# Windowed multi-head attention, then attention over tree-routed leaf network outputs

A Trainium2 kernel in raw Bass, and a series of changes to it. Each change is traced through the code, then its result is given.

The printed work is mostly `window_attention`, which runs each batch as two units of eight heads, 64 steps per unit, with the middle batches in a `Fori` loop. The four compute engines walk the same steps: the tensor engine writes scores, window scores and weighted values into PSUM, the scalar engine takes exponentials, the vector engine keeps row maxima, weights and totals, and Pool splits operands and scales the result into `att`. Side jobs listed in `JOBS` (projections, transposes, value and output products) pass one at a time, all but `d0` through `p_job`, spaced four steps apart. `late` yields the previous units' heads at fixed lags, so the stages of one head are spread over later steps. Semaphore counts computed from the unit, head and job index order most hand-overs between engines and DMAs.

## The inputs

The reference program's inputs, by name, type and shape:

~~~text
L0_attn_x: float32 [8, 1024, 256]
L0_attn_Wq: float32 [256, 256]
L0_attn_Wk: float32 [256, 256]
L0_attn_Wv: float32 [256, 256]
L0_attn_Wo: float32 [256, 256]
L0_ffn_q_node_w: float32 [15, 256]
L0_ffn_q_node_b: float32 [15]
L0_ffn_q_w1: float32 [16, 256, 64]
L0_ffn_q_b1: float32 [16, 64]
L0_ffn_q_w2: float32 [16, 64, 256]
L0_ffn_q_b2: float32 [16, 256]
L0_ffn_k_node_w: float32 [15, 256]
L0_ffn_k_node_b: float32 [15]
L0_ffn_k_w1: float32 [16, 256, 64]
L0_ffn_k_b1: float32 [16, 64]
L0_ffn_k_w2: float32 [16, 64, 256]
L0_ffn_k_b2: float32 [16, 256]
L0_ffn_v_node_w: float32 [15, 256]
L0_ffn_v_node_b: float32 [15]
L0_ffn_v_w1: float32 [16, 256, 64]
L0_ffn_v_b1: float32 [16, 64]
L0_ffn_v_w2: float32 [16, 64, 256]
L0_ffn_v_b2: float32 [16, 256]
~~~

## The kernel

This version passes the check below. Parts that the changes do not touch are left out, as marked.

~~~python
from contextlib import ExitStack
import concourse.bass as bass
from concourse import mybir
from concourse.alu_op_type import AluOpType as ALU
ACT = mybir.ActivationFunctionType
F32 = mybir.dt.float32
F32R = mybir.dt.float32r
BF16 = mybir.dt.bfloat16
P = 128
LN_EPS = 1e-5
B, S, C = 8, 1024, 256
HEADS, DH = 16, 16
WIN = 64
HALO = WIN // 2
QT = S // P
NBLK = S // WIN
GH = 8
DV = DH + 1
XPAD = HALO + S + (P - HALO)
VT = XPAD // P
KPAD = HALO + S + HALO
STEPS = GH * QT
SPLIT_ROWS = 6 * DH
ROWS = SPLIT_ROWS + 3
JOBS = {
    0: ["m", "V0", "V1", "T0", "T1", "q0", "q1", "k0", "k1", "d0", "V2", "V3", "V4", "S0", "X0", "X1"],
    1: ["m", "X2", "X3", "T0", "T1", "q0", "q1", "k0", "k1", "d0", "O0", "O1", "O2", "O3"],
}
PROJ = "qkd"
WIN_LAG, PAIR_LAG = 9, 19
EXP_LAGS = 10, 11, 12, 13
WEIGHT_LAGS = 13, 14
PV_LAGS = 15, 16
STACK_INC = 16 * 6
def present(kind, b, g):
    u = 2 * b + g
    return {
        "m": 1 <= u <= 2 * B,
        "T": 2 <= u <= 2 * B + 1,
        "q": 0 <= u + 1 < 2 * B, "k": 0 <= u + 1 < 2 * B, "d": 0 <= u + 1 < 2 * B,
        "X": b + 1 < B,
        "V": 0 <= b < B, "S": 0 <= b < B,
        "O": 1 <= b <= B,
    }[kind]
def counted(kinds, b, g, j):
    n = 0
    for bb in range(-1, B + 1):
        for gg in (0, 1):
            for jj, name in enumerate(JOBS[gg]):
                if (bb, gg, jj) >= (b, g, j):
                    return n
                if name[0] in kinds and present(name[0], bb, gg):
                    n += 1
    return n
def before(kinds, b, g, j):
    if isinstance(b, int):
        return counted(kinds, b, g, j)
    return counted(kinds, 2, g, j) + (b - 2) * (counted(kinds, 3, 0, 0) - counted(kinds, 2, 0, 0))
ALL_JOBS = "mTqkXVSO"
SPLIT_JOBS = "mTqkX"
def wait(eng, sem, value):
    if isinstance(value, int) and value <= 0:
        return
    eng.wait_ge(sem, value)
def alone(eng):
    eng.nop(nofuse=True)
def wait_alone(eng, sem, value):
    if not isinstance(value, int) or value > 0:
        eng.wait_ge(sem, value)
        alone(eng)
def window_attention(nc, x, w_q, w_k, w_v, w_o, x1):
    with ExitStack() as ctx:
        def sb(name, shape, dt=F32):
            return ctx.enter_context(nc.sbuf_tensor(name, shape, dt))
        def psum(name, shape):
            return ctx.enter_context(nc.psum_tensor(name, shape, F32))
        def sem(name):
            return ctx.enter_context(nc.semaphore(name))
# ... lines 79 to 160 left out
        def x_tiles(t, b):
            return t[bass.ds(b, 1), :, :].rearrange("o (t p) c -> p (o t) c", p=P)
        def batches(eng, unit):
            unit(-1, 0)
            unit(-1, 1)
            unit(0, 0)
            unit(0, 1)
            unit(1, 0)
            unit(1, 1)
            with eng.Fori(2, B - 1) as b:
                unit(b, 0)
                unit(b, 1)
            unit(B - 1, 0)
            unit(B - 1, 1)
            unit(B, 0)
            unit(B, 1)
        def has(b, lo, hi):
            return (lo <= b < hi) if isinstance(b, int) else lo <= 2 and hi > 6
        def has_scores(b):
            return not isinstance(b, int) or 0 <= b < B
        def job_at(step, lag):
            s = step - 1 - lag
            return s // 4 if s >= 0 and s % 4 == 0 else None
        def jobs(b, g, step, lag):
            j = job_at(step, lag)
            if j is not None and j < len(JOBS[g]):
                name = JOBS[g][j]
                bb = b if isinstance(b, int) else 2
                if present(name[0], bb, g):
                    yield j, name[0], int(name[1:] or 0)
        def late(b, g, step, lag):
            u = 2 * b + g
            for age in (2, 1):
                if isinstance(b, int) and not 0 <= u - age < 2 * B:
                    continue
                for h in range(GH):
                    if QT * h + lag == step + STEPS * (age - 1):
                        yield u - age, (g - age) % 2, h
        @block.sync
        def _(sp):
            for i, w in enumerate((w_q, w_k, w_v, w_o)):
                sp.dma_start(w_raw[:, i], w.rearrange("(a p) n -> p a n", p=P)).then_inc(s_w, 16)
            wait_alone(sp, s_const, 17)
            def unit(b, g):
                u = 2 * b + g
                if not isinstance(b, int) or 1 <= u <= 2 * B:
                    wait_alone(sp, s_mparts, u)
                    for part in range(3):
                        row = SPLIT_ROWS + part
                        sp.dma_start(q_stack[1 - g][row:row + 1, :, :],
                                     m_parts[:, part, :]).then_inc(s_mrow, 16)
                if g == 0 and has(b, -1, 0):
                    sp.dma_start(x_in[:], x_tiles(x, 0)).then_inc(s_x, 16)
                if g == 0 and has(b, 2, B + 1):
                    store(b - 2)
                    wait_alone(sp, s_store, 16 * (b - 1))
                if g == 0 and has(b, 0, B - 1):
                    wait_alone(sp, s_jmm, before(ALL_JOBS, b, 0, 0))
                    sp.dma_start(x_in[:], x_tiles(x, b + 1)).then_inc(s_x, 16)
                if g == 1 and has(b, 0, B):
                    values(b, 1)
                if g == 1 and isinstance(b, int) and b == B:
                    residual(b)
                for h in range(GH):
                    if g == 1 and h == 0 and has(b, 1, B):
                        residual(b)
                    if g == 0 and h == 6 and has(b, 0, B):
                        values(b, 0)
                    if not isinstance(b, int) or 0 <= u + 1 < 2 * B:
                        load_stack(b, g, h)
            def residual(b):
                wait_alone(sp, s_jmm, before(ALL_JOBS, b, 1, JOBS[1].index("X3") + 1))
                sp.dma_start(y[:], x_tiles(x, b - 1)).then_inc(s_xres, 16)
            def values(b, g):
                wait_alone(sp, s_jdone, before(ALL_JOBS, b, 0, JOBS[0].index("V4")) + 1)
                wait_alone(sp, s_pv, GH * (2 * b + g - 1))
                hs = slice(GH * g, GH * g + GH)
                sp.dma_start(v_win[g][:, 0::2], v_tiles[:, 0:VT - 1, hs]).then_inc(s_vwin[g], 16)
                sp.dma_start(v_win[g][0:64, 1::2], v_tiles[64:P, 0:VT - 1, hs]).then_inc(s_vwin[g], 16)
                sp.dma_start(v_win[g][64:P, 1::2], v_tiles[0:64, 1:VT, hs]).then_inc(s_vwin[g], 16)
            def load_stack(b, g, h):
                u = 2 * b + g
                n = 1 - g
                if h == 0:
                    wait_alone(sp, s_parts, 5 * (u + 2))
                    wait_alone(sp, s_twice, 5 * (u + 2))
                wait_alone(sp, s_win, GH * (u - 1) + h + 1)
                wait_alone(sp, s_diff, STEPS * u + QT * (h + 1))
                rows = slice(DH * h, DH * h + DH)
                half = SPLIT_ROWS // 2
                for parts, stack, cols in ((q_parts, q_stack[n], slice(0, S)),
# ... lines 252 to 257 left out
                    for i, src in enumerate(sources):
                        sp.dma_start(stack[half * i:half * i + half, h, cols], src).then_inc(s_stack[h], 16)
            def store(b):
                wait_alone(sp, s_norm, QT * (b + 1))
                sp.dma_start(x_tiles(x1, b), y[:]).then_inc(s_store, 16)
# ... lines 263 to 266 left out
        def _(pool):
            n = 0
            def const(ins):
                nonlocal n
                n += 1
                ins.then_inc(s_const, 1)
            const(nc.gpsimd.memset(ident[:], 0.0))
            const(nc.gpsimd.memset(window[:], 1.0))
            pool.wait_ge(s_const, 2)
            const(nc.gpsimd.affine_select(out=ident[:], in_=ident[:], compare_op=ALU.not_equal, fill=1.0,
                                          base=0, pattern=[[-1, P]], channel_multiplier=1))
            const(nc.gpsimd.affine_select(out=window[:], in_=window[:], compare_op=ALU.is_ge, fill=0.0,
                                          base=0, pattern=[[-1, WIN]], channel_multiplier=1))
            pool.wait_ge(s_const, 4)
            const(nc.gpsimd.affine_select(out=window[:], in_=window[:], compare_op=ALU.is_ge, fill=0.0,
                                          base=WIN - 1, pattern=[[1, WIN]], channel_multiplier=-1))
            const(nc.gpsimd.memset(ones[:], 1.0))
            const(nc.gpsimd.memset(neg_half[:], -0.5))
            for g in (0, 1):
                const(nc.gpsimd.memset(k_stack[g][0:ROWS, :, 0:HALO], 0.0))
                const(nc.gpsimd.memset(k_stack[g][0:ROWS, :, HALO + S:KPAD], 0.0))
            pool.wait_ge(s_const, 11)
            for g in (0, 1):
                const(nc.gpsimd.memset(k_stack[g][SPLIT_ROWS:ROWS, :, HALO:HALO + S], 1.0))
            pool.wait_ge(s_const, 13)
            const(nc.gpsimd.memset(v_tiles[:, :, :, DH:DV], 1.0))
            pool.wait_ge(s_const, 14)
            const(nc.gpsimd.memset(v_tiles[0:HALO, 0, :, DH:DV], 0.0))
            pool.wait_ge(s_const, 15)
            const(nc.gpsimd.memset(v_tiles[HALO:64, VT - 1, :, DH:DV], 0.0))
            assert n == 16
            pool.wait_ge(s_const, 16)
            nc.gpsimd.memset(v_tiles[64:P, VT - 1, :, DH:DV], 0.0).then_inc(s_const, 1)
            def unit(b, g):
                u = 2 * b + g
                if g == 0 and has(b, 2, B + 1):
                    spread(b - 2)
                for s in range(STEPS):
                    for j, kind, i in jobs(b, g, s, 3):
                        if kind == "m":
                            pool.wait_ge(s_jdone, before(ALL_JOBS, b, g, j) + 1)
                            wait(pool, s_mrow, 48 * (u - 1))
                            alone(pool)
                            nc.gpsimd.tensor_copy(m_parts[:, 1, :], m_rest[:]).then_inc(s_mmid, 1)
                            pool.wait_ge(s_mmid, u)
                            nc.gpsimd.tensor_tensor(m_parts[:, 2, :], m_rest[:], m_parts[:, 1, :],
                                                    ALU.subtract).then_inc(s_mparts, 1)
                        if kind in PROJ:
                            k = before(PROJ, b, g, j)
                            parts = {"q": q_parts, "k": k_parts, "d": d_parts}[kind]
                            low = 3 if kind == "q" else 1
                            cols = slice(512 * i, 512 * i + 512)
                            pool.wait_ge(s_mid, k + 1)
                            nc.gpsimd.tensor_tensor(parts[:, low, cols], rest[:], parts[:, 2, cols],
                                                    ALU.subtract).then_inc(s_parts, 1)
                    for w, o, h in late(b, g, s, PAIR_LAG):
                        if h % 2:
                            pair(b, g, w, h // 2)
                    if s == QT * (GH - 1) + PAIR_LAG - STEPS and g == 1 and has(b, 0, B):
                        pool.wait_ge(s_jdone, before(ALL_JOBS, b, 1, 0))
                        wait(pool, s_tot, 8 * b)
                        alone(pool)
                        nc.gpsimd.tensor_copy(v_sum[1][:], v_sum[0][:, GH:HEADS, :]).then_inc(s_vsum1, 1)
            def pair(b, g, w, p):
                k = 4 * w + p
                pool.wait_ge(s_inv, k + 1)
                if p == 0:
                    wait(pool, s_jdone, before(ALL_JOBS, b, g, JOBS[g].index("T1") + 1))
                t = total[:, p % 2].rearrange("p (a q) d -> p a q d", a=2)
                r = inv[:, p % 2].rearrange("p (a q) -> p a q", a=2).unsqueeze(3).to_broadcast([P, 2, QT, DH])
                dst = att[:, :, 32 * p:32 * p + 32].rearrange("p q (a d) -> p a q d", a=2)
                for a in (0, 1):
                    ins = nc.gpsimd.tensor_tensor(dst[:, a], t[:, a, :, 0:DH], r[:, a], ALU.mult)
                ins.then_inc(s_att, 1)
            def spread(b):
                pool.wait_ge(s_mv, QT * (b + 1))
                alone(pool)
                nc.gpsimd.tensor_scalar(var_eps[:], mean_var[:, :, 1], LN_EPS, None, ALU.add).then_inc(s_veps, 1)
                pool.wait_ge(s_veps, b + 1)
                nc.gpsimd.tensor_tensor(rstd[:], var_eps[:], neg_half[:], ALU.pow).then_inc(s_rstd, 1)
            batches(pool, unit)
            spread(B - 1)
        @block.tensor
        def _(pe):
            pe.wait_ge(s_const, 17)
            pe.wait_ge(s_wlo, 4)
            pe.wait_ge(s_whi, 4)
            def three(out, l_hi, l_lo, r_hi, r_lo, first, last):
                for n, (l, r) in enumerate(((l_hi, r_hi), (l_lo, r_hi), (l_hi, r_lo))):
                    ins = nc.tensor.matmul(out, l, r, start=first and n == 0, stop=last and n == 2)
                return ins
            def job(b, g, j, kind, i, part):
                u = 2 * b + g
                if part == 0:
                    wait(pe, s_jdone, before(ALL_JOBS, b, g, j))
                    if JOBS[g][j - 1] == "d0":
                        wait(pe, s_kdiff, before("d", b, g, j))
                    if kind == "m":
                        pe.wait_ge(s_max, STEPS * u)
                        alone(pe)
                    if kind == "T":
                        pe.wait_ge(s_att, 4 * (u - 1))
                    if kind == "X":
                        pe.wait_ge(s_x, 16 * (b + 2))
# ... lines 371 to 393 left out
                    for t in range(VT):
                        ins = nc.tensor.matmul(p_job[:, 0:C].rearrange("p (h d) -> p h d", d=DH),
                                               ones[:].to_broadcast([P, P]),
                                               v_tiles[:, t, :, 0:DH], start=t == 0, stop=t == VT - 1)
                if kind == "O":
                    q = 2 * i + part
                    for c in (0, 1):
                        cols = slice(P * q, P * q + P)
                        ins = three(p_job[:, C * (q % 2):C * (q % 2) + C], at_hi[:, c, cols],
                                    at_lo[:, c, cols], w_hi[:, 3, c, :], w_lo[:, 3, c, :], c == 0, c == 1)
                if part == 1:
                    ins.then_inc(s_jmm, 1)
            def unit(b, g):
                cur = has_scores(b)
                u = 2 * b + g
                for s in range(STEPS):
                    if cur:
                        if s == 0:
                            scores(u, g, 0, s_diff)
                        if s + 1 < STEPS:
                            scores(u, g, s + 1, s_diff)
                        scores(u, g, s, s_half)
                    for part in (0, 1):
                        for j, kind, i in jobs(b, g, s, part):
                            if kind != "d":
                                job(b, g, j, kind, i, part)
                    for w, o, hh in late(b, g, s, WIN_LAG):
                        window_scores(w, o, hh)
                    for part in (0, 1):
                        for w, o, hh in late(b, g, s, PV_LAGS[part]):
                            weighted_values(w, o, hh, part)
            def scores(u, g, s, which):
# ... lines 426 to 428 left out
                if which is s_diff:
                    if q == 0:
                        pe.wait_ge(s_stack[h], STACK_INC * (u + 1))
                    wait(pe, s_above, k - 1)
                    nc.tensor.matmul(p_diff[s % 2][:], qs, d_stack[0:SPLIT_ROWS, h, :],
                                     start=True, stop=True).then_inc(s_diff, 1)
                else:
                    wait(pe, s_max, k - 1)
                    nc.tensor.matmul(p_half[s % 2][:], qs,
                                     k_stack[g][0:SPLIT_ROWS, h, HALO + S // 2:HALO + S],
                                     start=True, stop=True).then_inc(s_half, 1)
            def window_scores(w, o, h):
                k = GH * w + h
                if h == 0:
                    pe.wait_ge(s_mrow, 48 * (w + 1))
                wait(pe, s_ww, 2 * k)
                for i in range(NBLK):
                    cols = slice(WIN * i, WIN * i + WIN)
                    ins = nc.tensor.matmul(p_win[:, cols], k_stack[o][0:ROWS, h, WIN * i:WIN * i + P],
                                           q_stack[o][0:ROWS, h, cols], start=True, stop=True)
                ins.then_inc(s_win, 1)
            def weighted_values(w, o, h, part):
                k = GH * w + h
                pe.wait_ge(s_ww, 2 * k + part + 1)
                if h == 0:
                    pe.wait_ge(s_vwin[o], 24 * (w - o) + 48)
                if h % 2 == 0 and part == 0:
                    wait(pe, s_tot, 4 * w + h // 2)
                for i in range(NBLK // 2 * part, NBLK // 2 * part + NBLK // 2):
                    at = 136 * (h % 2) + DV * (i // 2)
                    half = slice(64 * (i % 2), 64 * (i % 2) + 64)
                    ins = nc.tensor.matmul(p_pv[half, at:at + DV], w_win[:, h % 2, WIN * i:WIN * i + WIN],
                                           v_win[o][:, i, h, :], start=True, stop=True)
                if part == 1:
                    ins.then_inc(s_pv, 1)
            batches(pe, unit)
        @block.scalar
        def _(act):
            act.wait_ge(s_w, 64)
            for w in range(4):
                nc.scalar.activation(w_hi[:, w], w_raw[:, w], ACT.Copy).then_inc(s_whi, 1)
            def job(b, g, j, kind, i):
                u = 2 * b + g
                if kind == "d":
                    act.wait_ge(s_kdiff, before("d", b, g, j) + 1)
                    nc.scalar.activation(d_parts[:, 0, :], k_diff, ACT.Copy).then_inc(s_dhi, 1)
                    return
                act.wait_ge(s_jmm, before(ALL_JOBS, b, g, j) + 1)
                if kind == "m":
                    wait(act, s_mrow, 48 * (u - 1))
                    nc.scalar.activation(m_parts[:, 0, :], p_job[0:64, 0:P], ACT.Copy,
                                         scale=-1.0).then_inc(s_jact, 1)
# ... lines 481 to 485 left out
                if kind in PROJ:
                    if kind == "q" and i == 0:
                        for h in range(GH):
                            wait(act, s_stack[h], STACK_INC * (u + 1))
                    parts = {"q": q_parts, "k": k_parts}[kind]
                    nc.scalar.activation(parts[:, int(kind == "q"), 512 * i:512 * i + 512], p_job[:],
# ... lines 492 to 494 left out
                if kind == "V":
                    if i == 0:
                        for o in (0, 1):
                            wait(act, s_vwin[o], 48 * b)
                    n = min(2, VT - 2 * i)
                    nc.scalar.activation(
# ... lines 501 to 503 left out
            def unit(b, g):
                cur = has_scores(b)
                u = 2 * b + g
                for s in range(STEPS):
                    if cur:
                        k = STEPS * u + s
                        act.wait_ge(s_diff, k + 1)
                        wait(act, s_max, k - 3)
                        nc.scalar.activation(above[:, s % 4], p_diff[s % 2][:], ACT.Relu).then_inc(s_above, 1)
                    for j, kind, i in jobs(b, g, s, 2):
                        if kind in SPLIT_JOBS + "Vd":
                            job(b, g, j, kind, i)
                    for j, kind, i in jobs(b, g, s, 4):
                        if kind in PROJ:
                            if kind == "d":
                                act.wait_ge(s_drest, before("d", b, g, j) + 1)
                            else:
                                act.wait_ge(s_jdone, before(ALL_JOBS, b, g, j) + 1)
                            parts = {"q": q_parts, "k": k_parts, "d": d_parts}[kind]
                            nc.scalar.activation(parts[:, 2, 512 * i:512 * i + 512], rest[:],
                                                 ACT.Copy).then_inc(s_mid, 1)
                    for n in range(4):
                        for w, o, h in late(b, g, s, EXP_LAGS[n]):
                            exponential(GH * w + h, n // 2, n % 2)
            def exponential(k, again, bank):
                cols = slice(512 * bank, 512 * bank + 512)
                if again:
                    act.wait_ge(s_e1, 2 * k + bank + 1)
                    nc.scalar.activation(p_win[:, cols], p_win[:, cols], ACT.Exp).then_inc(s_e2, 1)
                else:
                    act.wait_ge(s_win, k + 1)
                    nc.scalar.activation(p_win[:, cols], p_win[:, cols], ACT.Exp, scale=DH ** -0.5).then_inc(s_e1, 1)
            batches(act, unit)
        @block.vector
        def _(dve):
# ... lines 539 to 543 left out
            for w in range(4):
                dve.wait_ge(s_whi, w + 1)
                nc.vector.tensor_tensor(w_lo[:, w], w_raw[:, w], w_hi[:, w].bitcast(F32),
                                        ALU.subtract).then_inc(s_wlo, 1)
            def job(b, g, j, kind, i):
                u = 2 * b + g
# ... lines 550 to 557 left out
                if kind == "m":
                    wait(dve, s_mparts, u - 1)
                    nc.vector.scalar_tensor_tensor(m_rest[:], p_job[0:64, 0:P], -1.0, m_parts[:, 0, :],
                                                   ALU.mult, ALU.subtract).then_inc(s_jdone, 1)
# ... lines 562 to 570 left out
                if kind in "qk":
                    if kind == "k" and i == 0:
                        dve.wait_ge(s_kfirst, before("d", b, g, j) + 1)
                    wait(dve, s_parts, before(PROJ, b, g, j))
                    parts = {"q": q_parts, "k": k_parts}[kind]
                    nc.vector.tensor_tensor(rest[:], p_job[:], parts[:, int(kind == "q"), 512 * i:512 * i + 512],
# ... lines 577 to 579 left out
                if kind == "S":
                    wait(dve, s_vsum1, b)
                    nc.vector.tensor_copy(v_sum[0][:, :, 0:DH],
                                          p_job[:, 0:C].rearrange("p (h d) -> p h d", d=DH)).then_inc(s_jdone, 1)
                if kind == "O":
                    if i == 0:
                        dve.wait_ge(s_xres, 16 * b)
                    nc.vector.tensor_tensor(y[:, 2 * i:2 * i + 2].rearrange("p t c -> p (t c)"), p_job[:],
                                            y[:, 2 * i:2 * i + 2].rearrange("p t c -> p (t c)"),
                                            ALU.add).then_inc(s_jdone, 1)
                    for q in range(2 * i, 2 * i + 2):
                        dve.wait_ge(s_jdone, before(ALL_JOBS, b, g, j) + 1)
# ... lines 592 to 596 left out
            def normalise(b, q):
                dve.wait_ge(s_rstd, b + 1)
                nc.vector.tensor_scalar(y[:, q], y[:, q], mean_var[:, q, 0:1], rstd[:, q:q + 1],
                                        ALU.subtract, ALU.mult).then_inc(s_norm, 1)
            def unit(b, g):
                cur = has_scores(b)
                u = 2 * b + g
                for s in range(STEPS):
                    h, q = s // QT, s % QT
                    if cur:
                        k = STEPS * u + s
                        dve.wait_ge(s_above, k + 1)
                        dve.wait_ge(s_half, k + 1)
                        alone(dve)
                        nc.vector.tensor_tensor_reduce(
                            out=above[:, s % 4], in0=p_half[s % 2][:], in1=above[:, s % 4], scale=1.0, scalar=-3.0e38,
                            op0=ALU.add, op1=ALU.max, accum_out=row_max[g][:, s:s + 1]).then_inc(s_max, 1)
                    if g == 0 and has(b, 2, B + 1) and 1 <= s <= QT:
                        normalise(b - 2, s - 1)
                    for j, kind, i in jobs(b, g, s, 2):
                        if kind != "V":
                            job(b, g, j, kind, i)
                    for j, kind, i in jobs(b, g, s, 4):
                        if kind in PROJ:
                            dve.wait_ge(s_mid, before(PROJ, b, g, j) + 1)
                            parts = {"q": q_parts, "k": k_parts, "d": d_parts}[kind]
                            copy, of = (0, 1) if kind == "q" else (3, 2)
                            cols = slice(512 * i, 512 * i + 512)
                            nc.vector.tensor_copy(parts[:, copy, cols], parts[:, of, cols]).then_inc(s_twice, 1)
                    for n in (0, 1):
                        for w, o, hh in late(b, g, s, WEIGHT_LAGS[n]):
                            weights(GH * w + hh, hh, n)
                    for w, o, hh in late(b, g, s, PAIR_LAG):
                        if hh % 2:
                            pair(b, w, o, hh // 2)
            def weights(k, h, bank):
                cols = slice(512 * bank, 512 * bank + 512)
                dve.wait_ge(s_e2, 2 * k + bank + 1)
                wait(dve, s_pv, k - 1)
                nc.vector.scalar_tensor_tensor(
                    w_win[:, h % 2, cols].rearrange("p (i j) -> p i j", j=WIN),
                    p_win[:, cols].rearrange("p (i j) -> p i j", j=WIN), 1.0,
                    window[:].unsqueeze(1).to_broadcast([P, NBLK // 2, WIN]),
                    ALU.subtract, ALU.mult).then_inc(s_ww, 1)
            def pair(b, w, o, p):
                k = 4 * w + p
                dve.wait_ge(s_pv, GH * w + 2 * p + 2)
                wait(dve, s_att, k - 1)
                if p == 0 and o == 0:
                    dve.wait_ge(s_jdone, before(ALL_JOBS, b, 1, 0))
                if p == 0 and o == 1:
                    dve.wait_ge(s_vsum1, b)
                sums = v_sum[o][:, 2 * p:2 * p + 2, :].unsqueeze(2).to_broadcast([P, 2, QT, DV])
                nc.vector.tensor_tensor(total[:, p % 2].rearrange("p (a q) d -> p a q d", a=2),
                                        p_pv[:, 0:2 * QT * DV].rearrange("p (a q d) -> p a q d", a=2, d=DV),
                                        sums, ALU.add).then_inc(s_tot, 1)
                dve.wait_ge(s_tot, k + 1)
                nc.vector.reciprocal(inv[:, p % 2], total[:, p % 2, :, DH]).then_inc(s_inv, 1)
            batches(dve, unit)
            for q in range(QT):
                normalise(B - 1, q)
NETS = 3
LEAVES, LEAF_W = 16, 64
HID = LEAVES * LEAF_W
MT = HID // P
NODES = LEAVES - 1
NODE_PAD = 16
SEL = 2 * LEAVES
FAR = 1.0e30
HALF = S // 2
ITEMS = [(n, t) for n in range(NETS) for t in (0, 1)]
R_JOBS = ["x0", "x1", "x2", "x3", "n0", "s0", "s1"]
R_AT = {2: 0, 3: 1, 4: 2, 5: 3, 6: 4, 8: 5, 9: 6}
A_STEPS = QT + 2
SET_STEPS = 7 + 2 * NETS
BIAS_STEPS = 2 + 13
def leaf_attention(nc, x1, nets, out):
    with ExitStack() as ctx:
        def sb(name, shape, dt=F32):
            return ctx.enter_context(nc.sbuf_tensor(name, shape, dt))
        def psum(name, shape):
            return ctx.enter_context(nc.psum_tensor(name, shape, F32))
        def sem(name):
            return ctx.enter_context(nc.semaphore(name))
# ... lines 681 to 686 left out
        def at(name, offset, shape, dt=F32):
            return nc.alloc_sbuf_tensor_at(name, shape, dt, offset=arena + offset)
# ... lines 689 to 776 left out
        NR = len(R_JOBS)
        NI = len(ITEMS)
        TREE = 9
        def tiles(t, b, first, count):
            rows = t[bass.ds(b, 1), P * first:P * first + P * count, :]
            return rows.rearrange("o (t p) c -> p (o t) c", p=P)
        def batches(eng, batch):
            batch(0, True)
            with eng.Fori(1, B - 1) as b:
                batch(b, True)
            batch(B - 1, False)
        @block.sync
        def _(sp):
            def load_x(b, r):
                sp.dma_start(x_tile[:, r % 2], tiles(x1, b, 2 * r, 2)).then_inc(s_xl[r % 2], 16)
            sp.wait_ge(s_set, 3)
            for n, (node_w, nb, w1, b1, w2, b2) in enumerate(nets):
                sp.dma_start(node_raw[NODE_PAD * n:NODE_PAD * n + NODES, :], node_w).then_inc(s_small, 16)
                sp.dma_start(node_b[:, n, 0:NODES], nb.partition_broadcast(P)).then_inc(s_small, 16)
                for part in (0, 1):
                    rows = slice(SEL * n + LEAVES * part, SEL * n + LEAVES * part + LEAVES)
                    sp.dma_start(b1_raw[rows, :], b1).then_inc(s_small, 16)
                    sp.dma_start(b2_raw[rows, :], b2).then_inc(s_small, 16)
            load_x(0, 0)
            load_x(0, 1)
            def piece(k):
                n, part = k // 4, k % 4
                w1, w2 = nets[n][2], nets[n][4]
                wait(sp, s_wlo, k - 1)
                if part < 2:
                    src = w1[:, P * part:P * part + P, :].rearrange("l p h -> p l h")
                else:
                    rows = w2.rearrange("l h c -> (l h) c").rearrange("(m p) c -> p m c", p=P)
                    src = rows[:, 4 * (part - 2):4 * (part - 2) + 4, :]
                sp.dma_start(stage[:, k % 2].rearrange("p (a c) -> p a c", a=src.shape[1]), src)\
                  .then_inc(s_wl[k % 2], 16)
            piece(0)
            piece(1)
            for r in (2, 3):
                sp.wait_ge(s_rmm, 1 + r - 1)
                load_x(0, r)
            for k in range(2, 4 * NETS):
                piece(k)
            def batch(b, more):
                for k in range(QT):
                    wait_alone(sp, s_store[k % 4], 16 * (QT // 4 * b + k // 4))
                    sp.dma_start(y[:, k % 4:k % 4 + 1], tiles(x1, b, k, 1)).then_inc(s_res[k % 4], 16)
                    if k == 3:
                        wait_alone(sp, s_l2, NI * (b + 1))
                    if more and k == 3:
                        for r in range(4):
                            if r >= 2:
                                wait_alone(sp, s_rmm, 1 + NR * (b + 1) + r - 1)
                            load_x(b + 1, r)
            batches(sp, batch)
        @block.gpsimd
        def _(pool):
            nc.gpsimd.memset(ident[:], 0.0).then_inc(s_set, 1)
            nc.gpsimd.memset(node_raw[:], 0.0).then_inc(s_set, 1)
            nc.gpsimd.memset(node_b[:], 0.0).then_inc(s_set, 1)
            nc.gpsimd.memset(is_hi[:], 0.0).then_inc(s_set, 1)
            nc.gpsimd.memset(is_lo[:], 0.0).then_inc(s_set, 1)
            nc.gpsimd.memset(neg_half[:], -0.5).then_inc(s_set, 1)
            done = 6
            pool.wait_ge(s_set, done)
            nc.gpsimd.affine_select(out=ident[:], in_=ident[:], compare_op=ALU.not_equal, fill=1.0,
                                    base=0, pattern=[[-1, P]], channel_multiplier=1).then_inc(s_set, 1)
            for n in range(NETS):
                for part, t in ((0, is_hi), (1, is_lo)):
                    done += 1
                    pool.wait_ge(s_set, done)
                    nc.gpsimd.affine_select(out=t[:], in_=t[:], compare_op=ALU.not_equal, fill=1.0,
                                            base=-(SEL * n + LEAVES * part), pattern=[[-1, LEAVES]],
                                            channel_multiplier=1).then_inc(s_set, 1)
            def spread(b, k):
                pool.wait_ge(s_mv, QT * b + k + 1)
                alone(pool)
                nc.gpsimd.tensor_scalar(var_eps[:, k % 2:k % 2 + 1], mean_var[:, k % 2, 1:2], LN_EPS, None,
                                        ALU.add).then_inc(s_veps, 1)
                pool.wait_ge(s_veps, QT * b + k + 1)
                nc.gpsimd.tensor_tensor(rstd[:, k % 2:k % 2 + 1], var_eps[:, k % 2:k % 2 + 1], neg_half[:],
                                        ALU.pow).then_inc(s_rstd, 1)
            def store(b, k):
                wait_alone(pool, s_norm, QT * b + k + 1)
                pool.dma_start(tiles(out, b, k, 1), y[:, k % 4:k % 4 + 1]).then_inc(s_store[k % 4], 16)
            def batch(b, more):
                for k in range(QT):
                    spread(b, k)
                    if k >= 1:
                        store(b, k - 1)
                store(b, QT - 1)
            batches(pool, batch)
            for i in range(4):
                pool.wait_ge(s_store[i], 16 * B * QT // 4)
        @block.tensor
        def _(pe):
            def three(out_, l_hi, l_lo, r_hi, r_lo, first, last, skip=False):
                for n, (l, r) in enumerate(((l_hi, r_hi), (l_lo, r_hi), (l_hi, r_lo))):
                    ins = nc.tensor.matmul(out_, l, r, start=first and n == 0, stop=last and n == 2,
                                           skip_group_check=skip)
                return ins
# ... lines 878 to 903 left out
            def first_layer(b, i, m):
                n, t = ITEMS[i]
                if i == 0 and m < 2:
                    wait(pe, s_plo, 2 * QT * b)
                else:
                    pe.wait_ge(s_hlo, MT * (NI * b + i) + m - 1)
# ... lines 910 to 918 left out
            def second_layer(b, i, m):
# ... lines 920 to 922 left out
                if m == 0:
                    if i >= 2:
                        pe.wait_ge(s_olo, NI * b + i - 1)
                    else:
                        wait(pe, s_ex, QT * b)
                pe.wait_ge(s_hlo, MT * (NI * b + i) + m + 1)
                alone(pe)
# ... lines 930 to 973 left out
            def weighted_values(b, k):
                pe.wait_ge(s_plo, 2 * (QT * b + k + 1))
                wait(pe, s_y, QT * b + k)
                for t in range(QT):
                    ins = three(p_out[:, 0:C], pt_hi[:, k % 2, t, :], pt_lo[:, k % 2, t, :],
                                val_hi[:, t, :], val_lo[:, t, :], t == 0, t == QT - 1)
                ins.then_inc(s_av, 1)
# ... lines 981 to 989 left out
            def batch(b, more):
# ... lines 991 to 993 left out
                if start:
                    pe.wait_ge(s_wlo, 2)
                for m in range(MT):
                    first_layer(b, 0, m)
                for i in range(NI):
                    if start:
                        pe.wait_ge(s_wlo, 4 * ITEMS[i][0] + 4)
                    if start and i + 1 < NI:
                        pe.wait_ge(s_wlo, 4 * ITEMS[i + 1][0] + 2)
                    for m in range(MT):
                        second_layer(b, i, m)
# ... lines 1005 to 1017 left out
        def _(act):
# ... lines 1019 to 1035 left out
            def piece(k):
                n, part = k // 4, k % 4
                act.wait_ge(s_wl[k % 2], 16 * (k // 2 + 1))
                if part < 2:
                    dst = w1_hi[:, n, part, :]
                else:
                    dst = w2_hi[:, n, 4 * (part - 2):4 * (part - 2) + 4, :].rearrange("p m c -> p (m c)")
                nc.scalar.activation(dst, stage[:, k % 2], ACT.Copy).then_inc(s_whi, 1)
            def hidden(b, i, m):
                act.wait_ge(s_h1, MT * (NI * b + i) + m + 1)
                nc.scalar.activation(hid_hi[:, m, :], p_one[m % 2][:], ACT.Relu).then_inc(s_hhi, 1)
# ... lines 1047 to 1054 left out
            def batch(b, more):
# ... lines 1056 to 1074 left out
                for k in range(A_STEPS):
# ... lines 1076 to 1083 left out
                    if k < QT:
                        act.wait_ge(s_ntop, QT * b + k + 1)
                        wait(act, s_inv, QT * b + k - 1)
                        nc.scalar.activation(probs[:, k % 2], p_pair[k % 2][:], ACT.Exp,
                                             bias=neg_top[:, k % 2:k % 2 + 1], scale=C ** -0.5,
# ... lines 1089 to 1091 left out
        def _(dve):
            dve.wait_ge(s_bias, 2)
            dve.wait_ge(s_set, SET_STEPS)
            done = 2
            def step(ins):
                nonlocal done
                done += 1
                ins.then_inc(s_bias, 1)
                dve.wait_ge(s_bias, done)
# ... lines 1101 to 1138 left out
            def tree(b):
                n = TREE * b
                def branch(parent, nodes, child):
                    nonlocal n
                    nc.vector.tensor_tensor(child[:, :, 1::2], parent, go[:, :, nodes], ALU.mult).then_inc(s_tree, 1)
                    n = n + 1
                    dve.wait_ge(s_tree, n)
                    nc.vector.tensor_tensor(child[:, :, 0::2], parent, child[:, :, 1::2],
                                            ALU.subtract).then_inc(s_tree, 1)
                    n = n + 1
                    dve.wait_ge(s_tree, n)
                nc.vector.tensor_copy(level1[:, :, 1:2], go[:, :, 0:1]).then_inc(s_tree, 1)
                nc.vector.tensor_scalar(level1[:, :, 0:1], go[:, :, 0:1], -1.0, 1.0,
                                        ALU.mult, ALU.add).then_inc(s_tree, 1)
                n = n + 2
                dve.wait_ge(s_tree, n)
# ... lines 1155 to 1158 left out
            def piece(k):
                n, part = k // 4, k % 4
                dve.wait_ge(s_whi, k + 1)
                if part < 2:
                    hi, lo = w1_hi[:, n, part, :], w1_lo[:, n, part, :]
                else:
                    ms = slice(4 * (part - 2), 4 * (part - 2) + 4)
                    hi, lo = (w[:, n, ms, :].rearrange("p m c -> p (m c)") for w in (w2_hi, w2_lo))
                nc.vector.tensor_tensor(lo, stage[:, k % 2], hi.bitcast(F32), ALU.subtract).then_inc(s_wlo, 1)
            def hidden(b, i, m):
                dve.wait_ge(s_hhi, MT * (NI * b + i) + m + 1)
                nc.vector.scalar_tensor_tensor(hid_lo[:, m, :], p_one[m % 2][:], 0.0,
                                               hid_hi[:, m, :].bitcast(F32), ALU.max,
                                               ALU.subtract).then_inc(s_hlo, 1)
# ... lines 1173 to 1180 left out
            def normalise(b, k):
                dve.wait_ge(s_rstd, QT * b + k + 1)
                nc.vector.tensor_scalar(y[:, k % 4], y[:, k % 4], mean_var[:, k % 2, 0:1], rstd[:, k % 2:k % 2 + 1],
                                        ALU.subtract, ALU.mult).then_inc(s_norm, 1)
# ... lines 1185 to 1245 left out
def kernel(**inputs):
# ... lines 1247 to 1251 left out
    for name in _IN1 + _IN2:
        a = np.ascontiguousarray(inputs[name])
        arrays[f"in_{name}"] = a
        aps[name] = nc.dram_tensor(f"in_{name}", a.shape, mybir.dt.from_np(a.dtype), kind="ExternalInput").ap()
    x1 = nc.dram_tensor("x1", (B, S, C), F32).ap()
    out = nc.dram_tensor("out_0", (B, S, C), F32, kind="ExternalOutput").ap()
# ... lines 1258 to 1261 left out
~~~

## The check

Each version is built for the chip and then run in the instruction-level simulator with its race detector on. The run must end, and the outputs must be finite and agree with the reference within bounds. A version can fail by a data race (a PSUM bank conflict among them), a semaphore race, a deadlock, NaN or inf, wrong values, a read of memory that it has not written, or a refusal by the build. The simulator fills memory that was never written with NaN and refuses most reads of bytes that still belong to an earlier tile.

## Change 1, to the kernel above

~~~diff
--- before.py
+++ after.py
@@ -193,8 +193,9 @@
             for age in (2, 1):
                 if isinstance(b, int) and not 0 <= u - age < 2 * B:
                     continue
+                drain = 3 if isinstance(b, int) and u - age == 2 * B - 1 and lag >= PV_LAGS[0] else 0
                 for h in range(GH):
-                    if QT * h + lag == step + STEPS * (age - 1):
+                    if QT * h + lag + drain == step + STEPS * (age - 1):
                         yield u - age, (g - age) % 2, h
         @block.sync
         def _(sp):
~~~

The change makes `late` yield the last unit's work three steps later for lags from `PV_LAGS[0]` up, leaving smaller lags in place. Two things are to be checked: whether every engine still visits each shifted step of the last unit exactly once, and whether the `s_att` count that the final `T0` waits for can be reached without an engine blocking on later work.

`drain` is 3 only for an integer `b` with `u - age` equal to 15, which is unit 16 at age 1 or unit 17 at age 2. The lags it moves are 15, 16 and 19, so `QT * h + lag + drain` runs from 18 to 74, 19 to 75 and 22 to 78. Age 1 takes sums 0 to 63 and age 2 takes 64 to 127. Each sum falls in one of the two ranges, so every head is yielded once, and engines that share a lag move together.

`T0` of unit 17 has index 3, so the tensor engine reaches it at step 13 and waits for `s_att` at 64, four pairs for each of 16 units. Head 7's weighted values are issued before that, at steps 10 and 11. Both `pair` functions follow at step 14, ahead of the vector engine's own `T0` job at step 15.

`weights` of head h, at step 8h + 13, waits for `s_pv` from head h - 2, whose second part now issues at step 8h + 3. No engine waits on later work, so count 64 arrives.

Verdict: it passes the check.

Result: the version passed the check.

## Change 2, to the kernel above

~~~diff
--- before.py
+++ after.py
@@ -24,10 +24,10 @@
 ROWS = SPLIT_ROWS + 3
 JOBS = {
     0: ["m", "V0", "V1", "T0", "T1", "q0", "q1", "k0", "k1", "d0", "V2", "V3", "V4", "S0", "X0", "X1"],
-    1: ["m", "X2", "X3", "T0", "T1", "q0", "q1", "k0", "k1", "d0", "O0", "O1", "O2", "O3"],
+    1: ["m", "X2", "X3", "q0", "T0", "T1", "q1", "k0", "k1", "d0", "O0", "O1", "O2", "O3"],
 }
 PROJ = "qkd"
-WIN_LAG, PAIR_LAG = 9, 19
+WIN_LAG, TOTAL_LAG, PAIR_LAG = 9, 18, 19
 EXP_LAGS = 10, 11, 12, 13
 WEIGHT_LAGS = 13, 14
 PV_LAGS = 15, 16
~~~

The change moves `q0` ahead of `T0` and `T1` in `JOBS[1]` and adds a constant `TOTAL_LAG` that nothing yet uses. Two things are to be checked: whether `q0`, now directly after `X3`, waits for everything that `X3` produces, and whether `pair` still overwrites `att` only after the later `T0` and `T1` have read it.

The first part of each job on the tensor engine runs `wait(pe, s_jdone, before(ALL_JOBS, b, g, j))`. For `q0`, now at index 3, the count covers every job of earlier units except `d0`, and `m`, `X2` and `X3` of this one. A counted job starts only when all earlier counted ones are done, so the count follows list order and includes `X3`. The projections keep the order `q0`, `q1`, `k0`, `k1`, `d0`, so counts over `PROJ` are the same. The scalar engine's `q0` moves from step 23 to step 15 and waits on `s_stack`; the last of those loads needs the window scores issued at step 1, which lie earlier.

`T0` and `T1` now have indices 4 and 5. Pool's `pair` with `p == 0` computes its wait from `JOBS[g].index("T1") + 1`, so the count includes `q0` and both transposes. It runs at step 27, and the vector part of `T1` at step 23. Later pairs stand behind it on Pool. `T0` at step 17 waits for `s_att` at `4 * (u - 1)`, whose last pair is issued at step 11.

Verdict: it passes the check.

Result: the version passed the check.

## Change 3, on top of change 2

~~~diff
--- before.py
+++ after.py
@@ -193,16 +193,18 @@
             for age in (2, 1):
                 if isinstance(b, int) and not 0 <= u - age < 2 * B:
                     continue
+                drain = 3 if isinstance(b, int) and u - age == 2 * B - 1 and lag >= PV_LAGS[0] else 0
                 for h in range(GH):
-                    if QT * h + lag == step + STEPS * (age - 1):
+                    if QT * h + lag + drain == step + STEPS * (age - 1):
                         yield u - age, (g - age) % 2, h
         @block.sync
         def _(sp):
             for i, w in enumerate((w_q, w_k, w_v, w_o)):
                 sp.dma_start(w_raw[:, i], w.rearrange("(a p) n -> p a n", p=P)).then_inc(s_w, 16)
-            wait_alone(sp, s_const, 17)
             def unit(b, g):
                 u = 2 * b + g
+                if g == 1 and has(b, -1, 0):
+                    wait_alone(sp, s_const, 17)
                 if not isinstance(b, int) or 1 <= u <= 2 * B:
                     wait_alone(sp, s_mparts, u)
                     for part in range(3):
@@ -324,7 +326,7 @@
                             pair(b, g, w, h // 2)
                     if s == QT * (GH - 1) + PAIR_LAG - STEPS and g == 1 and has(b, 0, B):
                         pool.wait_ge(s_jdone, before(ALL_JOBS, b, 1, 0))
-                        wait(pool, s_tot, 8 * b)
+                        wait(pool, s_tot, 2 * GH * b)
                         alone(pool)
                         nc.gpsimd.tensor_copy(v_sum[1][:], v_sum[0][:, GH:HEADS, :]).then_inc(s_vsum1, 1)
             def pair(b, g, w, p):
@@ -348,9 +350,7 @@
             spread(B - 1)
         @block.tensor
         def _(pe):
-            pe.wait_ge(s_const, 17)
-            pe.wait_ge(s_wlo, 4)
-            pe.wait_ge(s_whi, 4)
+            pe.wait_ge(s_const, 3)
             def three(out, l_hi, l_lo, r_hi, r_lo, first, last):
                 for n, (l, r) in enumerate(((l_hi, r_hi), (l_lo, r_hi), (l_hi, r_lo))):
                     ins = nc.tensor.matmul(out, l, r, start=first and n == 0, stop=last and n == 2)
@@ -406,6 +406,9 @@
             def unit(b, g):
                 cur = has_scores(b)
                 u = 2 * b + g
+                if g == 1 and has(b, -1, 0):
+                    pe.wait_ge(s_wlo, 4)
+                    pe.wait_ge(s_whi, 4)
                 for s in range(STEPS):
                     if cur:
                         if s == 0:
@@ -452,13 +455,12 @@
                 pe.wait_ge(s_ww, 2 * k + part + 1)
                 if h == 0:
                     pe.wait_ge(s_vwin[o], 24 * (w - o) + 48)
-                if h % 2 == 0 and part == 0:
-                    wait(pe, s_tot, 4 * w + h // 2)
-                for i in range(NBLK // 2 * part, NBLK // 2 * part + NBLK // 2):
-                    at = 136 * (h % 2) + DV * (i // 2)
-                    half = slice(64 * (i % 2), 64 * (i % 2) + 64)
-                    ins = nc.tensor.matmul(p_pv[half, at:at + DV], w_win[:, h % 2, WIN * i:WIN * i + WIN],
-                                           v_win[o][:, i, h, :], start=True, stop=True)
+                if part == 0:
+                    wait(pe, s_tot, k)
+                for t in range(QT // 2 * part, QT // 2 * part + QT // 2):
+                    ins = nc.tensor.matmul(p_pv[:, 2 * DV * t:2 * DV * t + 2 * DV].rearrange("p (n d) -> p n d", n=2),
+                                           w_win[:, h % 2, P * t:P * t + P],
+                                           v_win[o][:, 2 * t:2 * t + 2, h, :], start=True, stop=True)
                 if part == 1:
                     ins.then_inc(s_pv, 1)
             batches(pe, unit)
@@ -626,9 +628,14 @@
                     for n in (0, 1):
                         for w, o, hh in late(b, g, s, WEIGHT_LAGS[n]):
                             weights(GH * w + hh, hh, n)
+                    for w, o, hh in late(b, g, s, TOTAL_LAG):
+                        totals(b, w, o, hh)
                     for w, o, hh in late(b, g, s, PAIR_LAG):
                         if hh % 2:
-                            pair(b, w, o, hh // 2)
+                            k = GH * w + hh
+                            dve.wait_ge(s_tot, k + 1)
+                            nc.vector.reciprocal(inv[:, hh // 2 % 2],
+                                                 total[:, hh // 2 % 2, :, DH]).then_inc(s_inv, 1)
             def weights(k, h, bank):
                 cols = slice(512 * bank, 512 * bank + 512)
                 dve.wait_ge(s_e2, 2 * k + bank + 1)
@@ -638,20 +645,23 @@
                     p_win[:, cols].rearrange("p (i j) -> p i j", j=WIN), 1.0,
                     window[:].unsqueeze(1).to_broadcast([P, NBLK // 2, WIN]),
                     ALU.subtract, ALU.mult).then_inc(s_ww, 1)
-            def pair(b, w, o, p):
-                k = 4 * w + p
-                dve.wait_ge(s_pv, GH * w + 2 * p + 2)
-                wait(dve, s_att, k - 1)
-                if p == 0 and o == 0:
+            def totals(b, w, o, h):
+                k = GH * w + h
+                dve.wait_ge(s_pv, k + 1)
+                if h % 2 == 0:
+                    wait(dve, s_att, 4 * w + h // 2 - 1)
+                if h == 0 and o == 0:
                     dve.wait_ge(s_jdone, before(ALL_JOBS, b, 1, 0))
-                if p == 0 and o == 1:
+                if h == 0 and o == 1:
                     dve.wait_ge(s_vsum1, b)
-                sums = v_sum[o][:, 2 * p:2 * p + 2, :].unsqueeze(2).to_broadcast([P, 2, QT, DV])
-                nc.vector.tensor_tensor(total[:, p % 2].rearrange("p (a q) d -> p a q d", a=2),
-                                        p_pv[:, 0:2 * QT * DV].rearrange("p (a q d) -> p a q d", a=2, d=DV),
-                                        sums, ALU.add).then_inc(s_tot, 1)
-                dve.wait_ge(s_tot, k + 1)
-                nc.vector.reciprocal(inv[:, p % 2], total[:, p % 2, :, DH]).then_inc(s_inv, 1)
+                bank = p_pv[:, 0:2 * QT * DV].rearrange("p (q n d) -> p q n d", n=2, d=DV)
+                for n in (0, 1):
+                    rows = slice(64 * n, 64 * n + 64)
+                    ins = nc.vector.tensor_tensor(total[rows, h // 2 % 2, QT * (h % 2):QT * (h % 2) + QT, :],
+                                                  bank[rows, :, n, :],
+                                                  v_sum[o][rows, h, :].unsqueeze(1).to_broadcast([64, QT, DV]),
+                                                  ALU.add)
+                ins.then_inc(s_tot, 1)
             batches(dve, unit)
             for q in range(QT):
                 normalise(B - 1, q)
~~~

The change computes weighted values for two windows per matmul, adds `totals` per head, delays the last unit's tail, and moves or narrows start-up waits. Two things are to be checked: whether every `s_tot` wait names the count that makes `p_pv`, `total` and `v_sum` safe to reuse, and whether constants and weights are still ordered before their first readers without the early waits.

`totals` increments `s_tot` once per head. `wait(pe, s_tot, k)` thus means that heads 0 to k - 1 have been read from `p_pv`, `2 * GH * b` covers units 0 to 2b - 1 before `v_sum[1]` is rewritten, and the `s_att` wait frees the slot of `total`. These counts hold.

The weight waits still precede `q0`, and the sync engine's wait for 17 still precedes its stack loads, but it now follows the `x_in` load. Pool's last memset writes `v_tiles[64:P, VT - 1, :, DH:DV]` after a wait for 16, and no Pool wait for 17 follows. Pool's next instruction is the `q0` subtraction into `parts[:, low, cols]`, 128 partitions, behind `s_mid` at 1. That chain starts at the `x_in` load, which in the version it starts from stood behind count 17.

The Trainium skill, page GPSIMD Engine Reference, says that consecutive Pool instructions are no barrier between cores. It gives core k partitions 16k to 16k + 15 of every instruction; counted from the first partition of each, core 0 writes partitions 64 to 79 in the memset and core 4 writes them in the subtraction. Two cores may write the same partitions at once, which the check counts as a data race although the bytes differ.

Verdict: it fails with a data race.

Result: the version failed with a data race.

~~~text
RaceCondition: Serialization hazard (Pool instruction with Q7 core 0 writing SBUF partitions 64-79 then Pool instruction with Q7 core 4 writing SBUF partitions 64-79): the earlier instruction is Pool instruction #22 and engine Pool is only synchronized with Pool instructions through #21 when the current instruction issues; two Q7 cores both reading, or both writing, the same 16 SBUF partitions at the same time can corrupt data and hang the Pool engine (seen on trn2 hardware). Make the Pool engine wait for the earlier instruction's completion before it issues the current one.
Earlier instruction:
I-966 :  PL Memset wait:S[constants_step]>=16 out=[dt.float32@v_tiles_set+158864:[[2448, 64], [17, 16]]] mode=Const constant=0  update:S[constants_step]++1
Current instruction:
[cut]
~~~

## Change 4, on top of change 2

~~~diff
--- before.py
+++ after.py
@@ -200,9 +200,10 @@
         def _(sp):
             for i, w in enumerate((w_q, w_k, w_v, w_o)):
                 sp.dma_start(w_raw[:, i], w.rearrange("(a p) n -> p a n", p=P)).then_inc(s_w, 16)
-            wait_alone(sp, s_const, 17)
             def unit(b, g):
                 u = 2 * b + g
+                if g == 1 and has(b, -1, 0):
+                    wait_alone(sp, s_const, 17)
                 if not isinstance(b, int) or 1 <= u <= 2 * B:
                     wait_alone(sp, s_mparts, u)
                     for part in range(3):
@@ -297,6 +298,7 @@
             assert n == 16
             pool.wait_ge(s_const, 16)
             nc.gpsimd.memset(v_tiles[64:P, VT - 1, :, DH:DV], 0.0).then_inc(s_const, 1)
+            pool.wait_ge(s_const, 17)
             def unit(b, g):
                 u = 2 * b + g
                 if g == 0 and has(b, 2, B + 1):
@@ -324,7 +326,7 @@
                             pair(b, g, w, h // 2)
                     if s == QT * (GH - 1) + PAIR_LAG - STEPS and g == 1 and has(b, 0, B):
                         pool.wait_ge(s_jdone, before(ALL_JOBS, b, 1, 0))
-                        wait(pool, s_tot, 8 * b)
+                        wait(pool, s_tot, 2 * GH * b)
                         alone(pool)
                         nc.gpsimd.tensor_copy(v_sum[1][:], v_sum[0][:, GH:HEADS, :]).then_inc(s_vsum1, 1)
             def pair(b, g, w, p):
@@ -348,9 +350,7 @@
             spread(B - 1)
         @block.tensor
         def _(pe):
-            pe.wait_ge(s_const, 17)
-            pe.wait_ge(s_wlo, 4)
-            pe.wait_ge(s_whi, 4)
+            pe.wait_ge(s_const, 3)
             def three(out, l_hi, l_lo, r_hi, r_lo, first, last):
                 for n, (l, r) in enumerate(((l_hi, r_hi), (l_lo, r_hi), (l_hi, r_lo))):
                     ins = nc.tensor.matmul(out, l, r, start=first and n == 0, stop=last and n == 2)
@@ -406,6 +406,9 @@
             def unit(b, g):
                 cur = has_scores(b)
                 u = 2 * b + g
+                if g == 1 and has(b, -1, 0):
+                    pe.wait_ge(s_wlo, 4)
+                    pe.wait_ge(s_whi, 4)
                 for s in range(STEPS):
                     if cur:
                         if s == 0:
@@ -452,13 +455,12 @@
                 pe.wait_ge(s_ww, 2 * k + part + 1)
                 if h == 0:
                     pe.wait_ge(s_vwin[o], 24 * (w - o) + 48)
-                if h % 2 == 0 and part == 0:
-                    wait(pe, s_tot, 4 * w + h // 2)
-                for i in range(NBLK // 2 * part, NBLK // 2 * part + NBLK // 2):
-                    at = 136 * (h % 2) + DV * (i // 2)
-                    half = slice(64 * (i % 2), 64 * (i % 2) + 64)
-                    ins = nc.tensor.matmul(p_pv[half, at:at + DV], w_win[:, h % 2, WIN * i:WIN * i + WIN],
-                                           v_win[o][:, i, h, :], start=True, stop=True)
+                if part == 0:
+                    wait(pe, s_tot, k)
+                for t in range(QT // 2 * part, QT // 2 * part + QT // 2):
+                    ins = nc.tensor.matmul(p_pv[:, 2 * DV * t:2 * DV * t + 2 * DV].rearrange("p (n d) -> p n d", n=2),
+                                           w_win[:, h % 2, P * t:P * t + P],
+                                           v_win[o][:, 2 * t:2 * t + 2, h, :], start=True, stop=True)
                 if part == 1:
                     ins.then_inc(s_pv, 1)
             batches(pe, unit)
@@ -626,9 +628,14 @@
                     for n in (0, 1):
                         for w, o, hh in late(b, g, s, WEIGHT_LAGS[n]):
                             weights(GH * w + hh, hh, n)
+                    for w, o, hh in late(b, g, s, TOTAL_LAG):
+                        totals(b, w, o, hh)
                     for w, o, hh in late(b, g, s, PAIR_LAG):
                         if hh % 2:
-                            pair(b, w, o, hh // 2)
+                            k = GH * w + hh
+                            dve.wait_ge(s_tot, k + 1)
+                            nc.vector.reciprocal(inv[:, hh // 2 % 2],
+                                                 total[:, hh // 2 % 2, :, DH]).then_inc(s_inv, 1)
             def weights(k, h, bank):
                 cols = slice(512 * bank, 512 * bank + 512)
                 dve.wait_ge(s_e2, 2 * k + bank + 1)
@@ -638,20 +645,23 @@
                     p_win[:, cols].rearrange("p (i j) -> p i j", j=WIN), 1.0,
                     window[:].unsqueeze(1).to_broadcast([P, NBLK // 2, WIN]),
                     ALU.subtract, ALU.mult).then_inc(s_ww, 1)
-            def pair(b, w, o, p):
-                k = 4 * w + p
-                dve.wait_ge(s_pv, GH * w + 2 * p + 2)
-                wait(dve, s_att, k - 1)
-                if p == 0 and o == 0:
+            def totals(b, w, o, h):
+                k = GH * w + h
+                dve.wait_ge(s_pv, k + 1)
+                if h % 2 == 0:
+                    wait(dve, s_att, 4 * w + h // 2 - 1)
+                if h == 0 and o == 0:
                     dve.wait_ge(s_jdone, before(ALL_JOBS, b, 1, 0))
-                if p == 0 and o == 1:
+                if h == 0 and o == 1:
                     dve.wait_ge(s_vsum1, b)
-                sums = v_sum[o][:, 2 * p:2 * p + 2, :].unsqueeze(2).to_broadcast([P, 2, QT, DV])
-                nc.vector.tensor_tensor(total[:, p % 2].rearrange("p (a q) d -> p a q d", a=2),
-                                        p_pv[:, 0:2 * QT * DV].rearrange("p (a q d) -> p a q d", a=2, d=DV),
-                                        sums, ALU.add).then_inc(s_tot, 1)
-                dve.wait_ge(s_tot, k + 1)
-                nc.vector.reciprocal(inv[:, p % 2], total[:, p % 2, :, DH]).then_inc(s_inv, 1)
+                bank = p_pv[:, 0:2 * QT * DV].rearrange("p (q n d) -> p q n d", n=2, d=DV)
+                for n in (0, 1):
+                    rows = slice(64 * n, 64 * n + 64)
+                    ins = nc.vector.tensor_tensor(total[rows, h // 2 % 2, QT * (h % 2):QT * (h % 2) + QT, :],
+                                                  bank[rows, :, n, :],
+                                                  v_sum[o][rows, h, :].unsqueeze(1).to_broadcast([64, QT, DV]),
+                                                  ALU.add)
+                ins.then_inc(s_tot, 1)
             batches(dve, unit)
             for q in range(QT):
                 normalise(B - 1, q)
~~~

The change computes weighted values for two windows per matmul, sums them per head in `totals`, and moves start-up waits, adding one on `s_const` to the Pool block. Two things are to be checked: whether `totals` picks from `p_pv` the rows and columns that hold each window's own product, and whether every wait on `s_tot` matches its new one-per-head count.

One matmul takes `w_win[:, h % 2, P * t:P * t + P]`, whose 128 queries are window 2t in rows 0 to 63 and window 2t + 1 in rows 64 to 127. Its right operand holds the values of both windows, 17 columns each, so the 17 `p_pv` columns from 34t + 17n on belong to window 2t + n. `totals` reads rows 64n to 64n + 63 with `bank[rows, :, n, :]`, exactly the blocks where queries and values share a window. The eight matmuls of a head write all 272 columns on 128 rows before `s_pv` rises.

`s_tot` rises once per head, on the second add. The tensor engine waits for `k`, all earlier heads; the reciprocal waits for `k + 1` at the odd head, both heads of the pair; Pool waits for `2 * GH * b`, 16 heads per batch, before it rewrites `v_sum[1]`. Head h - 1 is totalled at step 8h + 10, after its products at 8h + 8 and before the wait at 8h + 15, so nothing circles.

At start-up, count 3 on `s_const` still means a complete `ident`, Pool's wait for 17 closes its own memsets, the sync engine's wait for 17 still precedes the stack loads that the first scores wait for, and the weight waits precede `q0`.

Verdict: it passes the check.

Result: the version passed the check.

## Change 5, on top of change 4

~~~diff
--- before.py
+++ after.py
@@ -193,8 +193,9 @@
             for age in (2, 1):
                 if isinstance(b, int) and not 0 <= u - age < 2 * B:
                     continue
+                drain = 3 if isinstance(b, int) and u - age == 2 * B - 1 and lag >= PV_LAGS[0] else 0
                 for h in range(GH):
-                    if QT * h + lag == step + STEPS * (age - 1):
+                    if QT * h + lag + drain == step + STEPS * (age - 1):
                         yield u - age, (g - age) % 2, h
         @block.sync
         def _(sp):
@@ -406,9 +407,6 @@
             def unit(b, g):
                 cur = has_scores(b)
                 u = 2 * b + g
-                if g == 1 and has(b, -1, 0):
-                    pe.wait_ge(s_wlo, 4)
-                    pe.wait_ge(s_whi, 4)
                 for s in range(STEPS):
                     if cur:
                         if s == 0:
~~~

The change delays the last unit's work by three steps for lags from `PV_LAGS[0]` up and removes the tensor engine's waits on `s_wlo` and `s_whi`. Two things are to be checked: whether other semaphores order the writes of `w_hi` and `w_lo` before the first projection reads them, and whether the delayed steps still satisfy the final `T0` wait on `s_att`.

The scalar engine writes `w_hi` with four increments of `s_whi`, and the vector engine writes each `w_lo[:, w]` after `dve.wait_ge(s_whi, w + 1)`. The first projection is `q0` in unit (-1, 1), where only `X0` to `X3` come before it, so its wait is `s_jdone` at 4. The vector engine's `unit` hands every kind but `V` to `job`, and its queue is strictly first in, first out, so those four jobs run behind all four subtractions, the last of which followed `s_whi` at 4. Both weight tensors are complete when `q0` starts, and later readers follow it on the tensor engine.

The delayed lags are 15, 16, 18 and 19. For head 7 of unit 15 the sums are 74, 75, 77 and 78, which are steps 10, 11, 13 and 14 of unit 17. `T0` has index 4, so the tensor engine waits for `s_att` at 64 only at step 17, after both product parts. The vector engine's `totals` and reciprocal precede its `T0` job at step 19, and Pool's `pair` comes at step 14. The sixteenth unit's fourth pair makes the count 64.

Verdict: it passes the check.

Result: the version passed the check.

## Change 6, on top of change 4

~~~diff
--- before.py
+++ after.py
@@ -193,8 +193,9 @@
             for age in (2, 1):
                 if isinstance(b, int) and not 0 <= u - age < 2 * B:
                     continue
+                drain = 3 if isinstance(b, int) and u - age == 2 * B - 1 and lag >= PV_LAGS[0] else 0
                 for h in range(GH):
-                    if QT * h + lag == step + STEPS * (age - 1):
+                    if QT * h + lag + drain == step + STEPS * (age - 1):
                         yield u - age, (g - age) % 2, h
         @block.sync
         def _(sp):
@@ -455,12 +456,13 @@
                 pe.wait_ge(s_ww, 2 * k + part + 1)
                 if h == 0:
                     pe.wait_ge(s_vwin[o], 24 * (w - o) + 48)
-                if part == 0:
-                    wait(pe, s_tot, k)
-                for t in range(QT // 2 * part, QT // 2 * part + QT // 2):
-                    ins = nc.tensor.matmul(p_pv[:, 2 * DV * t:2 * DV * t + 2 * DV].rearrange("p (n d) -> p n d", n=2),
-                                           w_win[:, h % 2, P * t:P * t + P],
-                                           v_win[o][:, 2 * t:2 * t + 2, h, :], start=True, stop=True)
+                if h % 2 == 0 and part == 0:
+                    wait(pe, s_tot, 4 * w + h // 2)
+                for i in range(NBLK // 2 * part, NBLK // 2 * part + NBLK // 2):
+                    at = 136 * (h % 2) + DV * (i // 2)
+                    half = slice(64 * (i % 2), 64 * (i % 2) + 64)
+                    ins = nc.tensor.matmul(p_pv[half, at:at + DV], w_win[:, h % 2, WIN * i:WIN * i + WIN],
+                                           v_win[o][:, i, h, :], start=True, stop=True)
                 if part == 1:
                     ins.then_inc(s_pv, 1)
             batches(pe, unit)
~~~

The change delays the last unit's late work by three steps and returns `weighted_values` to one matmul per window with a `4 * w + h // 2` wait on `s_tot`. Two things are to be checked: whether the `p_pv` columns that `weighted_values` writes are those that `totals` reads, and whether that `s_tot` wait protects `p_pv` when `totals` increments once per head.

For head 0 the 16 matmuls use `at = 136 * (h % 2) + DV * (i // 2)`, which runs from 0 to 119, so they write columns 0 to 135. `totals` still views `p_pv[:, 0:2 * QT * DV]`, 272 columns, as q, n and d. For n = 0 it reads columns 34q to 34q + 16, up to 254, and from q = 4 these lie at 136 and above, which only odd heads write.

The first `totals`, head 0 of unit 0, waits for `s_pv` at 1, head 0's own count. It stands at vector step 18. Head 1's `weights` come at step 21 on the same queue, and head 1's matmuls wait for them through `s_ww`. Columns 136 to 254 are therefore unwritten when the add reads some of them.

The wait `4 * w + h // 2` counts pairs while `s_tot` counts heads: head 2 waits for 1, although head 1's read makes 2. That wait alone does not show head 1's read done; for head 0 its value is 0 and `wait` emits nothing. The chip would compute wrong values too, since for an even head and q from 1 to 3 column 34q holds window 4q instead of 2q in rows 0 to 63.

Verdict: it reads memory that it has not written, or goes out of bounds.

Result: the version read memory that it had not written, or went out of bounds.

~~~text
RuntimeError: Attempt to read data for psum tensor p_pv (id: 6) accessed memory that's partially uninitialized
~~~
